# A change to a kernel

A Trainium2 kernel in raw Bass. Each change is traced through the code before it is run; then its result is given, and at the end why.

## The inputs

From the reference program:

~~~python
kernel_name = 'mk_adaln_d1_jaxref_r8_8e0eb6'
~~~

The reference program's inputs, by name, type and shape:

~~~text
L0_attn_x: float32 [8, 512, 128]
L0_attn_Wq: float32 [128, 128]
L0_attn_bq: float32 [128]
L0_attn_Wk: float32 [128, 128]
L0_attn_bk: float32 [128]
L0_attn_Wv: float32 [128, 128]
L0_attn_bv: float32 [128]
L0_attn_Wo: float32 [128, 128]
L0_attn_bo: float32 [128]
L0_attn_Wpk: float32 [128, 128]
L0_attn_bpk: float32 [128]
L0_attn_Wpq: float32 [128, 128]
L0_attn_bpq: float32 [128]
L0_attn_rel_emb: float32 [128, 128]
L0_ffn_gate_w: float32 [8, 128]
L0_ffn_expert_gate: float32 [8, 352, 128]
L0_ffn_expert_up: float32 [8, 352, 128]
L0_ffn_expert_down: float32 [8, 128, 352]
L0_ffn_shared_gate: float32 [352, 128]
L0_ffn_shared_up: float32 [352, 128]
L0_ffn_shared_down: float32 [128, 352]
L0_c: float32 [8, 128]
L0_wmod: float32 [128, 768]
~~~

## The kernel

This version passes the check below. Parts that the changes do not touch are left out, as marked.

~~~python
import numpy as np
import concourse.bass as bass
from concourse import mybir
from contextlib import ExitStack
F32 = mybir.dt.float32
BF16 = mybir.dt.bfloat16
ALU = mybir.AluOpType
ACT = mybir.ActivationFunctionType
AX = mybir.AxisListType
B, T, C = 8, 512, 128
H, D = 16, 8
P = 128
NB = T // P
R = P // D
NA = P // R
SPAN = 64
E, F = 8, 352
NE = E + 1
FC = [(0, 128), (128, 128), (256, 96)]
NF = len(FC)
SCALE = float(1.0 / np.sqrt(np.float32(D * 3)))
EPS = 1e-5
EW = 256
WIN = 256
SLOTS = 4
QUAD = 4
CHUNKS = NB * H // QUAD
C2P_SLOTS = 4
HG = 4
SEL = P // NB
VW = H * (D + 1) + SEL - D - 1
PARTS = (0, 0), (0, 1), (1, 0), (1, 1), (0, 2), (2, 0)
QK_ROWS = len(PARTS) * D
CONST = 64
ROWS = CONST + 9
TAB_V = (-48, -112)
TAB_W = 176
CHAIN = 96
FIRST_HEAD = 4
CHAIN_PREP = 1
def adaln_layer(nc, x, wq, wk, wv, wo, wpk, wpq, rel, rel_rev, cols, bv, gate_w, w_gate, w_up,
# ... lines 42 to 44 left out
    with ctx:
        def sb(name, shape, dt=F32):
            return ctx.enter_context(nc.sbuf_tensor(name, shape, dt))
        def sem(name):
            return ctx.enter_context(nc.semaphore(name))
        parts_dram = nc.dram_tensor("parts", [3, P, 2, T], BF16, kind="Internal").ap()
        ends_dram = nc.dram_tensor("end_parts", [3, 2 * H, 2, T], BF16, kind="Internal").ap()
        pk_dram = nc.dram_tensor("pk_parts", [3, P, P], BF16, kind="Internal").ap()
        skew_dram = nc.dram_tensor("c2p_windows", [H * NB * P * WIN + P], F32, kind="Internal")
        rows_dram = nc.dram_tensor("position_rows", [P, 2, EW], F32, kind="Internal")
# ... lines 55 to 68 left out
        eps_sb = sb("eps_sb", [P, 1])
        one_sb = sb("one_sb", [P, 1])
        fixed_sb = sb("fixed_sb", [ROWS, 3])
        spread_in = sb("spread_in", [QK_ROWS, P])
        spread_sb = sb("spread_sb", [QK_ROWS, P], BF16)
# ... lines 74 to 88 left out
        e_part = [p[0:2 * H, :, :] for p in part]
        q_rows = sb("q_rows", [ROWS, H, T], BF16)
        k_rows = [sb(f"k_rows{side}", [ROWS, H, T], BF16) for side in range(2)]
        gather_sb = sb("gather_sb", [P, SEL])
        win = sb("win", [P, SLOTS, NB, WIN])
# ... lines 94 to 121 left out
        ps = ctx.enter_context(nc.psum_tensor("ps", [P, 8, T], F32))
        ORDER = 0, 1, 2, 3
        def bank_of(h, n):
            return (h % 2) * NB if n == ORDER[0] else ORDER.index(n)
        PT0, XB, VB = 5, 7, 4
        RAW_BANK = XB, VB
        MEAN1, VAR1 = 1, 2
        loads, tabs, parts_out = sem("loads"), sem("tabs"), sem("parts_out")
        pk_out, pk_stacked, q_stacked = sem("pk_out"), sem("pk_stacked"), sem("q_stacked")
        fixed_loaded, rows_set = sem("fixed_loaded"), sem("rows_set")
        consts = sem("consts")
        setup_pe, setup_dve, setup_act = sem("setup_pe"), sem("setup_dve"), sem("setup_act")
        rows_out = sem("rows_out")
        chain, chain_prep, chain_setup, split_chain = (sem(n) for n in ("chain", "chain_prep", "chain_setup", "split_chain"))
# ... lines 136 to 139 left out
        qk_done, v_done, eq_done, ek_done = (sem(n) for n in ("qk_done", "v_done", "eq_done", "ek_done"))
# ... lines 141 to 154 left out
        LOADS = 20
        N_STACK = 2 * len(PARTS) + 12
        RAW_EXPERT = 4
        def raw_chunk(e, slot):
            return (e - RAW_EXPERT) * (NF + 1) + slot
        RAW_END = RAW_EXPERT + CHUNKS // (NF + 1)
        assert RAW_END <= NE
        def batches(eng, body):
            with eng.Fori(0, B - 1) as b:
                body(b, False)
            body(B - 1, True)
        block = ctx.enter_context(nc.Block())
        @block.sync
        def _(sp):
            sp.dma_start(fixed_sb[:, :], fixed).then_inc(fixed_loaded, 16)
            for dst, src in ((rel_sb[:, 0, :], rel), (rel_sb[:, 1, :], rel_rev), (cols_sb[:, :], cols),
                             (w_in[:, 3, :], wpk), (w_in[:, 4, :], wpq), (c_sb[:, :], c),
# ... lines 172 to 194 left out
            sp.wait_ge(pk_out, 16)
            for j, (iq, ik) in enumerate(PARTS):
                sp.dma_start(pk_rows[D * j:D * j + D, :, :],
                             pk_dram[ik].rearrange("(h d) s -> d h s", d=D)).then_inc(pk_stacked, 16)
            def load_window(h):
                sp.dma_start(win[:, h % SLOTS, :, :], bass.AP(skew_dram, h * NB * P * WIN, [[WIN, P], [P * WIN, NB], [1, WIN]])).then_inc(win_in[h % SLOTS], 16)
            def prepare(n):
# ... lines 202 to 214 left out
                sp.wait_ge(s_ps, n_heads)
                for j, (iq, ik) in enumerate(PARTS):
                    sp.dma_start(q_rows[D * j:D * j + D, :, :],
                                 parts_dram[iq, :, 0, :].rearrange("(h d) t -> d h t", d=D)).then_inc(q_stacked, 16)
                for j, (iq, ik) in enumerate(PARTS):
                    for rows in k_rows:
                        sp.dma_start(rows[D * j:D * j + D, :, :],
                                     parts_dram[ik, :, 1, :].rearrange("(h d) t -> d h t", d=D)).then_inc(stacked, 16)
                sp.wait_ge(e_parts, n1)
                for i in range(3):
                    sp.dma_start(ends_dram[i], e_part[i]).then_inc(parts_out, 16)
                for c in range(CHUNKS):
# ... lines 227 to 235 left out
                    if c < 3:
                        for side in range(2):
                            hs = slice(side * H, side * H + H)
                            for rows, r, col in ((q_rows, CONST + 3 * side + c, 0), (k_rows[side], CONST + 6 + c, 1)):
                                sp.dma_start(rows[r:r + 1, :, :],
                                             ends_dram[c, hs, col, :].rearrange("(o h) t -> o h t", o=1)).then_inc(stacked, 16)
                    if c == C2P_SLOTS + 1:
# ... lines 243 to 246 left out
                for k in range(C2P_SLOTS):
                    sp.wait_ge(c2p_out[k], c2p_waits[1])
            sp.wait_ge(rows_set, 3)
            prepare(0)
            for dst, src in ((wg_sb[:, :, :], w_gate), (wu_sb[:, :, :], w_up),
# ... lines 252 to 274 left out
        def _(pe):
            def mm(o, l, r_, start=True, stop=True):
                return pe.matmul(o, l, r_, start=start, stop=stop)
# ... lines 278 to 285 left out
            def expand_k(hn, bank):
                mm(ps[:, bank, :], spread_sb[:, :], k_rows[0][0:QK_ROWS, hn, :]).then_inc(xk_ps, 1)
            def prep_mean(n):
                pe.wait_ge(x_loaded, n * 16 + 16)
                mm(ps[:, MEAN1, :], ones_c[:, :], x_in[:, :]).then_inc(mean1, 1)
            def prep_var(n):
                pe.wait_ge(sq1s, n + 1)
                mm(ps[:, VAR1, :], ones_c[:, :], rstd1).then_inc(var1, 1)
            def prep_qk(n):
                pe.wait_ge(h1s, n + 1)
                mm(ps[:, XB, :], w_in[:, 0, :], hT[:, :]).then_inc(q_ps, 1)
                mm(ps[:, VB, :], w_in[:, 1, :], hT[:, :]).then_inc(k_ps, 1)
            def prep_v_ends(n):
                pe.wait_ge(qk_done, n + 1)
                for t in range(NB):
                    last = mm(ps[:, XB, t * P:(t + 1) * P], hT[:, t * P:(t + 1) * P], w_in[:, 2, :])
                last.then_inc(v_ps, 1)
                mm(ps[0:2 * H, VB, :], ends[:, 0, :], qk[:, 0, :]).then_inc(eq_ps, 1)
            def prep_ends_k(n):
                pe.wait_ge(v_done, n + 1)
                mm(ps[0:2 * H, XB, :], ends[:, 1, :], qk[:, 1, :]).then_inc(ek_ps, 1)
            def prep_raw(n, c):
                g, i = divmod(c, NB)
                if c == 0:
                    pe.wait_ge(q_stacked, n * (16 * len(PARTS)) + 16 * len(PARTS))
                    pe.wait_ge(ek_done, n + 1)
                elif c == 1:
                    pe.wait_ge(eq_done, n + 1)
                else:
                    pe.wait_ge(c2p_done, n * CHUNKS + c - 1)
                for j in range(QUAD):
                    h = g * QUAD + j
                    last = mm(ps[:, RAW_BANK[c % 2], j * P:(j + 1) * P], q_rows[0:QK_ROWS, h, i * P:(i + 1) * P],
                              pk_rows[:, h, :])
                last.then_inc(raw_ps, 1)
            def start_heads(n):
                pe.wait_ge(stacked, n * (16 * N_STACK) + 16 * N_STACK)
                pe.wait_ge(c2p_done, n * CHUNKS + CHUNKS)
                expand_k(0, XB)
            pe.wait_ge(setup_dve, 5)
            for stage in (prep_mean, prep_var, prep_qk, prep_v_ends, prep_ends_k):
                stage(0)
            pe.wait_ge(pk_stacked, 16 * len(PARTS))
            for c in range(CHUNKS):
                prep_raw(0, c)
            def scores_base(h, n, i, start, stop, keys=(0, P), side=None):
                j = (i + n) % NB
                side = side if side is not None else int(j > i)
                o = ps[:, bank_of(h, n), i * P + keys[0]:i * P + keys[1]]
                return mm(o, q_rows[:, h, i * P:(i + 1) * P], k_rows[side][:, h, j * P + keys[0]:j * P + keys[1]], start, stop)
            def scores_first(b, h):
                part = ps[:, bank_of(h, 0), :].rearrange("p (i k) -> p i k", i=NB)
                for i in range(NB):
                    scores_base(h, 0, i, i == 0, False, (0, SPAN), 0)
                    scores_base(h, 0, i, False, False, (SPAN, P), 1)
                pe.wait_ge(xk_done, b * H + h + 1)
                kx = k_exps[h % 2][:, :].rearrange("p (n k) -> p n k", n=NB)
                for q0 in (0, P // 2):
                    for a in range(NA):
                        side = int(a >= NA // 2)
                        v = q0 - R * a - TAB_V[side]
                        last = mm(part[q0:q0 + P // 2, :, R * a:R * a + R], tab[side][:, h, v:v + P // 2],
                                  kx[:, :, R * a:R * a + R], False, a == NA - 1)
                last.then_inc(s_ps, 1)
            def scores_rest(b, h):
                if h > 0:
                    pe.wait_ge(exp_done, b * (H * NB) + h * NB)
                kx = k_exps[h % 2][:, :].rearrange("p (n k) -> p n k", n=NB)
                for n in ORDER[1:]:
                    part = ps[:, bank_of(h, n), :].rearrange("p (i k) -> p i k", i=NB)
                    wrap = 0 if n == 3 else NB - 1
                    order = [i for i in range(NB) if i != wrap]
                    for i in order:
                        scores_base(h, n, i, i == order[0], False)
                    if n == 1:
                        for a in range(NA // 2):
                            ks, v = slice(R * a, R * a + R), SPAN - R * a - P - TAB_V[1]
                            mm(part[SPAN:P, 0:NB - 1, ks], tab[1][:, h, v:v + SPAN], kx[:, 1:NB, ks], False, False)
                    if n == 3:
                        for a in range(NA // 2, NA):
                            ks, v = slice(R * a, R * a + R), P - R * a - TAB_V[0]
                            mm(part[0:SPAN, 1:NB, ks], tab[0][:, h, v:v + SPAN], kx[:, 0:NB - 1, ks], False, False)
                    scores_base(h, n, wrap, False, True).then_inc(s_ps, 1)
            def transpose_probs(b, h, i):
                pe.wait_ge(exp_done, b * (H * NB) + h * NB + i + 1)
                if i >= 2:
                    pe.wait_ge(t_dve, b * (2 * H) + 2 * h + i - 1)
                elif h > 0:
                    pe.wait_ge(t_act, b * (2 * H) + 2 * (h - 1) + i + 1)
                for n in range(NB):
                    j = (i + n) % NB
                    last = pe.transpose(ps[:, PT0 + i % 2, j * P:(j + 1) * P], probs[:, h % 2, i, bank_of(h, n) - h % 2, :], id_sb[:, :])
                last.then_inc(t_ps, 1)
            def times_v(b, h):
                if h + 3 < H:
                    pe.wait_ge(xk_done, b * H + h + 4)
                elif h > 0:
                    pe.wait_ge(pv_copied, b * H + h)
                pe.wait_ge(t_dve, b * (2 * H) + 2 * h + 2)
                pe.wait_ge(t_act, b * (2 * H) + 2 * h + 2)
                for j in range(NB):
                    last = mm(ps[SEL * j:SEL * (j + 1), XB, :], v_sb[:, j, (D + 1) * h:(D + 1) * h + SEL], pT_sb[:, j, :])
                last.then_inc(pv_ps, 1)
            def sum_blocks(b, g):
                pe.wait_ge(pv_copied, b * H + (g + 1) * HG)
                for h in range(HG):
                    last = mm(ps[SEL * h:SEL * (h + 1), VB, :], gather_sb[:, :], pv_part[h][:, :])
                last.then_inc(sum_ps, 1)
            def transpose_context(b, g):
                pe.wait_ge(rows_copied, b * (H // HG) + g + 1)
                for i in range(NB):
                    last = pe.transpose(ps[:, VB, i * P:(i + 1) * P], ctx_rows[:, g % 2, i * P:(i + 1) * P], id_sb[:, :])
                last.then_inc(cq_ps, 1)
            def first_head(n):
                scores_first(n, 0)
                scores_rest(n, 0)
                pe.wait_ge(xk_done, n * H + 1)
                expand_k(1, XB)
            def second_head(n):
                scores_first(n, 1)
                pe.wait_ge(xk_done, n * H + 2)
                expand_k(2, XB)
            start_heads(0)
            pe.wait_ge(tabs, 16 * 2 * H)
            first_head(0)
            second_head(0)
            def body(b, last_batch):
                for h in range(1, H + 2):
                    if h < H:
                        scores_rest(b, h)
                    if h > HG and h % HG == 2 and h < H:
                        sum_blocks(b, h // HG - 1)
                    if h >= 2:
                        times_v(b, h - 2)
                    if h > HG and h % HG == 2:
                        transpose_context(b, h // HG - 1)
                    if h <= H:
                        transpose_probs(b, h - 1, 0)
                        transpose_probs(b, h - 1, 1)
                    if h < H - 1:
                        if h > HG and h % HG == 2:
                            pe.wait_ge(ctx_done, b * (H // HG) + h // HG)
                        scores_first(b, h + 1)
                    if h < H - 2:
                        if h >= 2:
                            pe.wait_ge(pv_copied, b * H + h - 1)
                        else:
                            pe.wait_ge(xk_done, b * H + h + 2)
                        expand_k(h + 2, XB)
                    if h <= H:
                        transpose_probs(b, h - 1, 2)
                        transpose_probs(b, h - 1, 3)
                    if not last_batch and h == H:
                        prep_mean(b + 1)
                if not last_batch:
                    prep_var(b + 1)
                sum_blocks(b, H // HG - 1)
                transpose_context(b, H // HG - 1)
                pe.wait_ge(ctx_done, (b + 1) * (H // HG))
                for i in range(NB):
                    last = pe.transpose(ps[:, PT0, i * P:(i + 1) * P], ctx_sb[:, i, :], id_sb[:, :])
                last.then_inc(ct_ps, 1)
                pe.wait_ge(ct_done, b + 1)
                mm(ps[:, PT0 + 1, :], w_in[:, 5, :], ctxT[:, :]).then_inc(wo_ps, 1)
                pe.wait_ge(x1_done, b + 1)
                mm(ps[:, PT0, :], ones_c[:, :], x1[:, :]).then_inc(mean2, 1)
                pe.wait_ge(sq2s, b + 1)
                mm(ps[:, PT0 + 1, :], ones_c[:, :], rstd2[:, :]).then_inc(var2, 1)
                pe.wait_ge(h2s, b + 1)
                for t in range(NB):
                    last = mm(ps[:, PT0, t * E:(t + 1) * E], h2[:, t * P:(t + 1) * P], gw_sb[:, :])
                last.then_inc(lg_ps, 1)
                preps = [] if last_batch else [prep_v_ends, prep_ends_k]
                def up(e):
                    for f, (f0, fn) in enumerate(FC):
                        u = e * NF + f
                        if u >= 2:
                            pe.wait_ge(hid_done, b * (NE * NF) + u - 1)
                        if not last_batch and RAW_EXPERT <= e < RAW_END:
                            prep_raw(b + 1, raw_chunk(e, f))
                        mm(ps[0:fn, u % 2, :], wg_sb[:, e, f0:f0 + fn], h2[:, :])
                        mm(ps[0:fn, 2 + u % 2, :], wu_sb[:, e, f0:f0 + fn], h2[:, :]).then_inc(gu_ps, 1)
                def down(e):
                    pe.wait_ge(hid_done, b * (NE * NF) + (e + 1) * NF)
                    if e >= 2:
                        pe.wait_ge(acc_done, b * NE + e - 1)
                    if e == 0:
                        pe.wait_ge(gate_in, b + 1)
                    for t in range(NB):
                        for f, (f0, fn) in enumerate(FC):
                            last = mm(ps[:, PT0 + e % 2, t * C:(t + 1) * C], hid[0:fn, (e % 2) * NF + f, t * P:(t + 1) * P],
                                      wd_sb[0:fn, e, f, :], f == 0, f == NF - 1)
                    last.then_inc(dn_ps, 1)
                pe.wait_ge(ffn_loads, 16 * 5)
                up(0)
                if not last_batch:
                    prep_qk(b + 1)
                for e in range(NE):
                    if not last_batch and e == NE - 2:
                        start_heads(b + 1)
                    if not last_batch and e == NE - 1:
                        pe.wait_ge(hid_done, (b + 1) * (NE * NF))
                        first_head(b + 1)
                    if e + 1 < NE:
                        up(e + 1)
                        if not last_batch and RAW_EXPERT <= e + 1 < RAW_END:
                            prep_raw(b + 1, raw_chunk(e + 1, NF))
                    down(e)
                    if e < len(preps):
                        preps[e](b + 1)
                if not last_batch:
                    second_head(b + 1)
                pe.wait_ge(acc_done, (b + 1) * NE)
                for t in range(NB):
                    last = pe.transpose(ps[:, PT0 + 1, t * P:(t + 1) * P], acc[:, t, :], id_sb[:, :])
                last.then_inc(at_ps, 1)
                pe.wait_ge(y_done, b + 1)
            batches(pe, body)
        @block.scalar
        def _(act):
            act.wait_ge(loads, 16 * LOADS)
            act.activation(mod_in[:, :], c_sb[:, :], ACT.Silu).then_inc(setup_act, 1)
            act.wait_ge(consts, 1)
            def square(n, cent, sq, xc, rstd):
                act.wait_ge(cent, n + 1)
                act.activation(rstd, xc, ACT.Square).then_inc(sq, 1)
            def log_var(n, var, done, rstd, bank):
                act.wait_ge(var, n + 1)
                act.activation(rstd, ps[:, bank, :], ACT.Ln, bias=eps_sb[:, 0:1]).then_inc(done, 1)
            def exp_half(n, done, rstd):
                act.wait_ge(done, n * 2 + 1)
                act.activation(rstd, rstd, ACT.Exp, scale=-0.5).then_inc(done, 1)
            square(0, cent1, sq1s, xc1, rstd1)
            log_var(0, var1, rstd1s, rstd1, VAR1)
            exp_half(0, rstd1s, rstd1)
            def copy_probs(b, h, i):
                act.wait_ge(t_ps, b * (H * NB) + h * NB + i + 1)
                act.activation(pT_sb[:, :, i * P:(i + 1) * P], ps[:, PT0 + i % 2, :].rearrange("p (n q) -> p n q", n=NB),
                               ACT.Copy).then_inc(t_act, 1)
            def copy_rows(b, g):
                act.wait_ge(sum_ps, b * (H // HG) + g + 1)
                act.activation(ctx_rows[:, g % 2, :], ps[:, VB, :], ACT.Copy).then_inc(rows_copied, 1)
            def exps(b, h):
                act.wait_ge(max_done, b * H + h + 1)
                for i in range(NB):
                    act.activation(probs[:, h % 2, i, :, :], ps[:, h % 2:h % 2 + NB, i * P:(i + 1) * P], ACT.Exp,
                                   bias=neg_max[:, h % 2, i:i + 1]).then_inc(exp_done, 1)
            exps(0, 0)
            def body(b, last_batch):
                for h in range(H + 2):
                    if h > HG and h % HG == 2:
                        copy_rows(b, h // HG - 1)
                    if h >= 2:
                        if (h - 2) % HG >= 2:
                            act.wait_ge(res_loaded, b * 16 + 16)
                        act.wait_ge(pv_ps, b * H + h - 1)
                        act.activation(pv_part[(h - 2) % HG][:, :], ps[:, XB, :], ACT.Copy).then_inc(pv_copied, 1)
                    if 0 < h < H:
                        exps(b, h)
                    if 1 <= h <= H:
                        copy_probs(b, h - 1, 2)
                        copy_probs(b, h - 1, 3)
                    if not last_batch and h == H:
                        square(b + 1, cent1, sq1s, xc1, rstd1)
                copy_rows(b, H // HG - 1)
                if not last_batch:
                    log_var(b + 1, var1, rstd1s, rstd1, VAR1)
                square(b, cent2, sq2s, xc2[:, :], rstd2[:, :])
                log_var(b, var2, rstd2s, rstd2[:, :], PT0 + 1)
                exp_half(b, rstd2s, rstd2[:, :])
                if not last_batch:
                    exp_half(b + 1, rstd1s, rstd1)
                act.wait_ge(gate_in, b + 1)
                act.activation(gp[:, :, :], gl[:, :, :], ACT.Exp).then_inc(gate_exp, 1)
                def silu(e):
                    for f, (f0, fn) in enumerate(FC):
                        u = e * NF + f
                        act.wait_ge(gu_ps, b * (NE * NF) + u + 1)
                        if u >= 2:
                            act.wait_ge(hid_done, b * (NE * NF) + u - 1)
                        act.activation(sg[0:fn, u % 2, :], ps[0:fn, u % 2, :], ACT.Silu).then_inc(silu_done, 1)
                silu(0)
                for e in range(NE):
                    if e + 1 < NE:
                        silu(e + 1)
                if not last_batch:
                    act.wait_ge(dn_ps, (b + 1) * NE)
                    exps(b + 1, 0)
            batches(act, body)
        @block.gpsimd
        def _(pool):
            pool.memset(one_sb[:, :], 1.0)
            pool.wait_ge(fixed_loaded, 16)
            for i in range(2):
                pool.tensor_copy(k_rows[i][:, :, :], fixed_sb[:, 1 + i:2 + i].unsqueeze(2).to_broadcast([ROWS, H, T])).then_inc(rows_set, 1)
            one_b = one_sb[:, :].unsqueeze(2).to_broadcast([P, 2, T])
            def split(parts, src, rest, n, before, done_sem):
                for i in range(3):
                    value = src if i == 0 else rest
                    ins = pool.tensor_tensor(parts[i], value, one_b[0:value.shape[0]], ALU.mult)
                    if i == 2:
                        ins.then_inc(done_sem, 1)
                        pool.wait_ge(done_sem, n + 1)
                        return
                    ins.then_inc(split_chain, 1)
                    pool.wait_ge(split_chain, n * 8 + before + 2 * i + 1)
                    pool.tensor_tensor(rest, value, parts[i], ALU.subtract).then_inc(split_chain, 1)
                    pool.wait_ge(split_chain, n * 8 + before + 2 * i + 2)
            def split_batch(n):
                pool.wait_ge(h1s, n + 1)
                pool.wait_ge(qk_done, n + 1)
                if not isinstance(n, int):
                    pool.wait_ge(parts_out, n * 96)
                split([p[:, :, :] for p in part], qk[:, :, :], norm1[:, :, :], n, 0, qk_parts)
                pool.wait_ge(eq_done, n + 1)
                pool.wait_ge(ek_done, n + 1)
                pool.wait_ge(parts_out, n * 96 + 48)
                split(e_part, ends_qk, ends_qk, n, 4, e_parts)
            pool.wait_ge(rows_set, 3)
            split_batch(0)
            with pool.Fori(1, B) as n:
                split_batch(n)
        @block.vector
        def _(dve):
            dve.wait_ge(fixed_loaded, 16)
            dve.tensor_copy(q_rows[:, :, :], fixed_sb[:, 0:1].unsqueeze(2).to_broadcast([ROWS, H, T])).then_inc(rows_set, 1)
            dve.memset(ones_c[:, :], 1.0 / C)
            dve.memset(v_sb[:, :, :], 1.0)
            dve.memset(win[:, :, :, :], 0.0).then_inc(win_zero, 1)
            dve.memset(eps_sb[:, :], EPS).then_inc(consts, 1)
            dve.wait_ge(loads, 16 * LOADS)
            dve.tensor_copy(spread_sb[:, :], spread_in[:, :]).then_inc(consts, 1)
            done = [0]
            def link_setup(ins):
                done[0] += 1
                ins.then_inc(chain_setup, 1)
                dve.wait_ge(chain_setup, done[0])
            dve.wait_ge(setup_pe, 1)
            link_setup(dve.tensor_copy(mods[:, :, :].rearrange("p b i -> p i b"),
                                 ps[:, 0, 0:6 * B].rearrange("p (i b) -> p i b", i=6)))
            for i in (1, 4):
                link_setup(dve.tensor_scalar(mods[:, :, i], mods[:, :, i], 1.0, None, ALU.add))
            for i in (2, 5):
                g = mods[:, :, i]
                link_setup(dve.tensor_scalar(mod_t[:, :, 0], g, 0.0, 2.0, ALU.is_ge, ALU.mult))
                link_setup(dve.tensor_scalar(mod_t[:, :, 0], mod_t[:, :, 0], 1.0, None, ALU.subtract))
                link_setup(dve.scalar_tensor_tensor(mod_t[:, :, 1], g, -1.0, g, ALU.mult, ALU.max))
                link_setup(dve.tensor_scalar(mod_t[:, :, 1], mod_t[:, :, 1], 0.25, None, ALU.max))
                link_setup(dve.tensor_tensor(g, mod_t[:, :, 0], mod_t[:, :, 1], ALU.mult))
            link_setup(dve.tensor_copy(mod_next[:, :], mods[:, 0, :]))
            dve.wait_ge(setup_pe, 3)
            for k, col in enumerate((2, 3)):
                link_setup(dve.tensor_scalar(pos[:, k, :], ps[:, 1 + k, 0:P], cols_sb[:, col:col + 1], None, ALU.add))
            end = [[pos[:, 0, 0:1], pos[:, 0, P - 1:P]], [pos[:, 1, P - 1:P], pos[:, 1, 0:1]]]
            for k, scale in enumerate((1.0, SCALE)):
                for side in range(2):
                    dve.tensor_scalar(ends[:, k, side * H:(side + 1) * H], own_sb[:, :], end[k][side], scale,
                                      ALU.mult, ALU.mult)
            lead = EW // 2 - SPAN + 1
            for side in range(2):
                row = ext[:, side, :]
                link_setup(dve.tensor_scalar(row[:, lead:lead + P], pos[:, 1, :], end[1][side], None, ALU.subtract))
                dve.tensor_copy(row[:, 0:lead], row[:, lead:lead + 1].to_broadcast([P, lead])).then_inc(setup_dve, 1)
                dve.tensor_copy(row[:, lead + P:EW], row[:, lead + P - 1:lead + P].to_broadcast([P, EW - lead - P])).then_inc(setup_dve, 1)
            link_setup(dve.tensor_copy(mod_t[:, 0, 0:1], end[0][1]))
            link_setup(dve.tensor_scalar(pos[:, 0, :], pos[:, 0, :], mod_t[:, 0, 0:1], None, ALU.subtract))
            rest = xc2[:, 0:P]
            for i in range(3):
                value = pos[:, 0, :] if i == 0 else rest
                if i < 2:
                    link_setup(dve.tensor_copy(pk_part[:, i, :], value))
                    link_setup(dve.tensor_tensor(rest, value, pk_part[:, i, :], ALU.subtract))
                else:
                    dve.tensor_copy(pk_part[:, i, :], value).then_inc(setup_dve, 1)
            pchain = [0]
            def step(ins, n):
                pchain[0] += 1
                ins.then_inc(chain_prep, 1)
                dve.wait_ge(chain_prep, n * CHAIN_PREP + pchain[0])
            def prep_centre(n):
                pchain[0] = 0
                dve.wait_ge(mean1, n + 1)
                dve.tensor_tensor(xc1, x_in[:, :], ps[:, MEAN1, :], ALU.subtract).then_inc(cent1, 1)
            def prep_norm(n):
                dve.wait_ge(rstd1s, n * 2 + 2)
                step(dve.tensor_tensor(xc1, xc1, rstd1, ALU.mult), n)
                dve.tensor_scalar(hT[:, :], xc1, mod_next[:, 1:2], mod_next[:, 0:1], ALU.mult, ALU.add).then_inc(h1s, 1)
            def prep_qk(n):
                dve.wait_ge(q_ps, n + 1)
                dve.tensor_scalar(qk[:, 0, :], ps[:, XB, :], cols_sb[:, 0:1], SCALE, ALU.add, ALU.mult)
                dve.wait_ge(k_ps, n + 1)
                dve.tensor_scalar(qk[:, 1, :], ps[:, VB, :], cols_sb[:, 1:2], None, ALU.add).then_inc(qk_done, 1)
            def prep_v_ends(n):
                dve.wait_ge(v_ps, n + 1)
                dve.tensor_tensor(v_heads[:, :, :, 0:D],
                                  ps[:, XB, :].rearrange("p (n h d) -> p n h d", n=NB, h=H),
                                  bv_sb[:, :].rearrange("p (h d) -> p h d", h=H).unsqueeze(1).to_broadcast([P, NB, H, D]),
                                  ALU.add).then_inc(v_done, 1)
                dve.wait_ge(eq_ps, n + 1)
                dve.tensor_copy(ends_qk[:, 0, :], ps[0:2 * H, VB, :]).then_inc(eq_done, 1)
            def prep_ends_k(n):
                dve.wait_ge(ek_ps, n + 1)
                dve.tensor_copy(ends_qk[:, 1, :], ps[0:2 * H, XB, :]).then_inc(ek_done, 1)
            place_b = place_sb[:, :].unsqueeze(1).to_broadcast([P, T // R, R])
            def expand_k(n, h, bank):
                dve.wait_ge(xk_ps, n * H + h + 1)
                dve.tensor_tensor(k_exps[h % 2][:, :].rearrange("p (a r) -> p a r", r=R),
                                  ps[:, bank, :].rearrange("p (a r) -> p a r", r=R), place_b, ALU.mult).then_inc(xk_done, 1)
            def make_c2p(n, c):
                dve.wait_ge(raw_ps, n * CHUNKS + c + 1)
                if not isinstance(n, int) or c >= C2P_SLOTS:
                    dve.wait_ge(c2p_out[c % C2P_SLOTS], n * (16 * CHUNKS // C2P_SLOTS) + (c // C2P_SLOTS) * 16)
                for j in range(QUAD):
                    row = ps[:, RAW_BANK[c % 2], j * P:(j + 1) * P]
                    last = dve.scalar_tensor_tensor(c2p[:, c % C2P_SLOTS, j, :], mask_sb[:, :], row[:, 0:1], row,
                                                    ALU.mult, ALU.add)
                last.then_inc(c2p_done, 1)
            prep_centre(0)
            prep_norm(0)
            prep_qk(0)
            prep_v_ends(0)
            prep_ends_k(0)
            assert pchain[0] == CHAIN_PREP, pchain
            for c in range(CHUNKS):
                make_c2p(0, c)
            expand_k(0, 0, XB)
            at = [0, 0]
            def signal(ins):
                at[1] += 1
                ins.then_inc(chain, 1)
                return at[1]
            def wait_for(number):
                dve.wait_ge(chain, at[0] * CHAIN + number)
            def link(ins):
                wait_for(signal(ins))
            def max_of(b, h, n):
                dve.wait_ge(s_ps, b * (H * NB) + h * NB + ORDER.index(n) + 1)
                return dve.tensor_reduce(mx[:, h % 2, n, :], part_n(h, n), AX.X, ALU.max)
            def part_n(h, n):
                return ps[:, bank_of(h, n), :].rearrange("p (i k) -> p i k", i=NB)
            def first_add(b, h):
                dve.wait_ge(win_in[h % SLOTS], b * (16 * H // SLOTS) + 16 * (h // SLOTS) + 16)
                dve.wait_ge(s_ps, b * (H * NB) + h * NB + 1)
                return signal(dve.tensor_tensor(part_n(h, 0), part_n(h, 0), win[:, h % SLOTS, :, SPAN:SPAN + P], ALU.add))
            def head_max(b, h):
                w = win[:, h % SLOTS, :, :]
                dve.wait_ge(s_ps, b * (H * NB) + h * NB + ORDER.index(1) + 1)
                part = part_n(h, 1)[:, 0:NB - 1, 0:SPAN]
                added1 = signal(dve.tensor_tensor(part, part, w[:, 0:NB - 1, SPAN + P:WIN], ALU.add))
                max_of(b, h, 2)
                dve.wait_ge(s_ps, b * (H * NB) + h * NB + ORDER.index(3) + 1)
                part = part_n(h, 3)[:, 1:NB, SPAN:P]
                added3 = signal(dve.tensor_tensor(part, part, w[:, 1:NB, 0:SPAN], ALU.add))
                wait_for(added1)
                max_of(b, h, 1)
                wait_for(added3)
                link(max_of(b, h, 3))
                dve.tensor_reduce(neg_max[:, h % 2, :], mx[:, h % 2, :, :].rearrange("p n i -> p i n"), AX.X, ALU.max,
                                  negate=True).then_inc(max_done, 1)
            def first_head(b):
                wait_for(first_add(b, 0))
                max_of(b, 0, 0)
                head_max(b, 0)
                expand_k(b, 1, XB)
            first_head(0)
            assert at[1] == FIRST_HEAD
            def body(b, last_batch):
                at[:] = b, FIRST_HEAD
                link(dve.tensor_copy(mod_cur[:, :], mods[:, bass.ds(b, 1), :].rearrange("p a i -> p (a i)")))
                def copy_probs(h, i):
                    dve.wait_ge(t_ps, b * (H * NB) + h * NB + i + 1)
                    dve.tensor_copy(pT_sb[:, :, i * P:(i + 1) * P],
                                    ps[:, PT0 + i % 2, :].rearrange("p (n q) -> p n q", n=NB)).then_inc(t_dve, 1)
                def context(g):
                    dve.wait_ge(cq_ps, b * (H // HG) + g + 1)
                    v = ps[:, VB, :].rearrange("p (i h d) -> p i h d", i=NB, h=HG)
                    link(dve.reciprocal(rsum[:, :, :], v[:, :, :, D]))
                    dve.tensor_tensor(ctx_sb[:, :, g * HG * D:(g + 1) * HG * D].rearrange("p i (h d) -> p i h d", h=HG),
                                      v[:, :, :, 0:D], rsum[:, :, :].unsqueeze(3).to_broadcast([P, NB, HG, D]),
                                      ALU.mult).then_inc(ctx_done, 1)
                for h in range(H + 1):
                    if 0 < h < H:
                        head_max(b, h)
                    if h > HG and h % HG == 2:
                        context(h // HG - 1)
                    if h > 0:
                        copy_probs(h - 1, 0)
                        copy_probs(h - 1, 1)
                    if h < H - 1:
                        added = first_add(b, h + 1)
                    if h < H - 2:
                        expand_k(b, h + 2, XB)
                    if h < H - 1:
                        wait_for(added)
                        max_of(b, h + 1, 0)
                if not last_batch:
                    link(dve.tensor_copy(mod_next[:, :], mods[:, bass.ds(b + 1, 1), :].rearrange("p a i -> p (a i)")))
                    prep_centre(b + 1)
                context(H // HG - 1)
                n = b + 1
                dve.wait_ge(ct_ps, b + 1)
                dve.tensor_copy(ctxT[:, :], ps[:, PT0, :]).then_inc(ct_done, 1)
                dve.wait_ge(wo_ps, b + 1)
                link(dve.tensor_scalar(x1[:, :], ps[:, PT0 + 1, :], cols_sb[:, 4:5], mod_cur[:, 2:3], ALU.add, ALU.mult))
                dve.wait_ge(res_loaded, b * 16 + 16)
                dve.tensor_tensor(x1[:, :], x1[:, :], x_res[:, :], ALU.add).then_inc(x1_done, 1)
                dve.wait_ge(x1_done, b + 1)
                dve.wait_ge(mean2, b + 1)
                dve.tensor_tensor(xc2[:, :], x1[:, :], ps[:, PT0, :], ALU.subtract).then_inc(cent2, 1)
                dve.wait_ge(rstd2s, b * 2 + 2)
                link(dve.tensor_tensor(xc2[:, :], xc2[:, :], rstd2[:, :], ALU.mult))
                dve.tensor_scalar(h2[:, :], xc2[:, :], mod_cur[:, 4:5], mod_cur[:, 3:4], ALU.mult, ALU.add).then_inc(h2s, 1)
                if not last_batch:
                    prep_norm(n)
                def hidden(e, chunks=range(NF)):
                    for f in chunks:
                        fn = FC[f][1]
                        u = e * NF + f
                        if not last_batch and RAW_EXPERT <= e < RAW_END:
                            make_c2p(n, raw_chunk(e, f))
                        dve.wait_ge(silu_done, b * (NE * NF) + u + 1)
                        if e >= 2:
                            dve.wait_ge(dn_ps, b * NE + e - 1)
                        dve.tensor_tensor(hid[0:fn, (e % 2) * NF + f, :], sg[0:fn, u % 2, :], ps[0:fn, 2 + u % 2, :],
                                          ALU.mult).then_inc(hid_done, 1)
                    if not last_batch and RAW_EXPERT <= e < RAW_END:
                        make_c2p(n, raw_chunk(e, NF))
                def add_expert(e):
                    dve.wait_ge(dn_ps, b * NE + e + 1)
                    if e > 0:
                        dve.wait_ge(acc_done, b * NE + e)
# ... lines 817 to 825 left out
                def wide_(a):
                    return a.unsqueeze(2).to_broadcast([P, NB, E])
                idx = index_sb[:, :].unsqueeze(1).to_broadcast([P, NB, E])
                dve.wait_ge(lg_ps, b + 1)
                link(dve.tensor_copy(g1[:, :, :], ps[:, PT0, 0:NB * E].rearrange("p (n e) -> p n e", e=E)))
# ... lines 831 to 873 left out
def shape_constants():
    r = np.arange(P)
    q, row = np.arange(QK_ROWS), np.arange(ROWS)
    key_parts = [k for _, k in PARTS]
    first = np.array([k not in key_parts[:j] for j, k in enumerate(key_parts)])
    return {
        "ident": np.eye(P, dtype=np.float32),
# ... lines 881 to 889 left out
def kernel(**inputs):
# ... lines 891 to 912 left out
    ins = [nc.dram_tensor("in_" + k, v.shape, F32, kind="ExternalInput").ap() for k, v in arrays.items()]
    out = nc.dram_tensor("out", [B, C, T], F32, kind="ExternalOutput").ap()
# ... lines 915 to 918 left out
~~~

## The check

Each version is built for the chip and then run in the instruction-level simulator with its race detector on. The run must end, and the outputs must be finite and agree with the reference within bounds. A version can fail by a data race, a semaphore race, a deadlock, NaN or inf, wrong values, a read of memory that it has not written, or a refusal by the build. The simulator fills memory that was never written with NaN and refuses most reads of bytes that still belong to an earlier tile.

## Change 1, to the kernel above

~~~diff
--- before.py
+++ after.py
@@ -503,6 +503,8 @@
             batches(pe, body)
         @block.scalar
         def _(act):
+            act.wait_ge(fixed_loaded, 16)
+            act.activation(k_rows[1][:, :, :], fixed_sb[:, 2:3].unsqueeze(2).to_broadcast([ROWS, H, T]), ACT.Copy).then_inc(rows_set, 1)
             act.wait_ge(loads, 16 * LOADS)
             act.activation(mod_in[:, :], c_sb[:, :], ACT.Silu).then_inc(setup_act, 1)
             act.wait_ge(consts, 1)
@@ -575,9 +577,6 @@
         @block.gpsimd
         def _(pool):
             pool.memset(one_sb[:, :], 1.0)
-            pool.wait_ge(fixed_loaded, 16)
-            for i in range(2):
-                pool.tensor_copy(k_rows[i][:, :, :], fixed_sb[:, 1 + i:2 + i].unsqueeze(2).to_broadcast([ROWS, H, T])).then_inc(rows_set, 1)
             one_b = one_sb[:, :].unsqueeze(2).to_broadcast([P, 2, T])
             def split(parts, src, rest, n, before, done_sem):
                 for i in range(3):
@@ -601,18 +600,18 @@
                 pool.wait_ge(ek_done, n + 1)
                 pool.wait_ge(parts_out, n * 96 + 48)
                 split(e_part, ends_qk, ends_qk, n, 4, e_parts)
-            pool.wait_ge(rows_set, 3)
             split_batch(0)
             with pool.Fori(1, B) as n:
                 split_batch(n)
         @block.vector
         def _(dve):
-            dve.wait_ge(fixed_loaded, 16)
-            dve.tensor_copy(q_rows[:, :, :], fixed_sb[:, 0:1].unsqueeze(2).to_broadcast([ROWS, H, T])).then_inc(rows_set, 1)
             dve.memset(ones_c[:, :], 1.0 / C)
             dve.memset(v_sb[:, :, :], 1.0)
             dve.memset(win[:, :, :, :], 0.0).then_inc(win_zero, 1)
             dve.memset(eps_sb[:, :], EPS).then_inc(consts, 1)
+            dve.wait_ge(fixed_loaded, 16)
+            for i, rows in enumerate((q_rows, k_rows[0])):
+                dve.tensor_copy(rows[:, :, :], fixed_sb[:, i:i + 1].unsqueeze(2).to_broadcast([ROWS, H, T])).then_inc(rows_set, 1)
             dve.wait_ge(loads, 16 * LOADS)
             dve.tensor_copy(spread_sb[:, :], spread_in[:, :]).then_inc(consts, 1)
             done = [0]
~~~

### Trace

1. The diff, hunk by hunk.
- Scalar queue: gains a wait on `fixed_loaded` and an ACT.Copy of `fixed_sb[:, 2:3]` into `k_rows[1]`, with +1 on `rows_set`.
- Pool head: loses `pool.wait_ge(fixed_loaded, 16)` and both `tensor_copy` fills with their `rows_set` increments. `memset(one_sb)` stays.
- Pool before `split_batch(0)`: loses `pool.wait_ge(rows_set, 3)`.
- Vector queue: the `q_rows` fill moves below four memsets, and `k_rows[0]` joins it; each adds +1 on `rows_set`.

2. Does `rows_set` still reach 3? Scalar contributes 1, and the Vector loop over `(q_rows, k_rows[0])` contributes 2, so the total is 3. The remaining printed waiter is Sync's `sp.wait_ge(rows_set, 3)` before `prepare(0)`. Three is the final total, so no subset of increments can meet it early. The count is sound.

3. Are the columns and shapes kept? The old fills used column 0 for `q_rows`, 1 for `k_rows[0]` and 2 for `k_rows[1]`. The new loop takes `fixed_sb[:, i:i + 1]` with i=0 for `q_rows` and i=1 for `k_rows[0]`; Scalar takes 2:3. Each output is [73, 16, 512] bf16 in SBUF, 8192 elements per partition, below ScalarE's 64K free limit. ACT.Copy with SBUF operands and a bf16 output is ordinary there. Values are unchanged.

4. Can the new Scalar wait block? `fixed_loaded` rises by 16 from Sync's first DMA, which precedes every Sync wait. Scalar then proceeds to `loads` and Silu. Vector's wait on the same semaphore follows `win_zero` and the first `consts` increment, so those signals come no later than before. No cycle appears.

5. Are the fills ordered with later DMA writes and PE reads? Sync writes `q_rows[D*j...]` and both `k_rows` only inside `prepare`, after `rows_set` 3. PE reads `q_rows` in `prep_raw` after `q_stacked`, and `k_rows[0]` in `expand_k` after `stacked`. Both counters are raised by DMAs issued behind that wait, so every fill is complete by then.

6. The removed Pool block carried waits. What else did they order? The Pool queue starts with `pool.memset(one_sb[:, :], 1.0)`, which has no `then_inc`. Its reader is in `split`: `pool.tensor_tensor(parts[i], value, one_b[0:value.shape[0]], ALU.mult)`, where `one_b` is a broadcast view of `one_sb`.

7. Before the change, the two Pool fills stood after the memset and raised `rows_set`; Pool then waited for 3. That total needed both Pool fills complete, and they follow the memset in the same queue. Thus a Pool-raised semaphore stood between the memset and the multiply.

8. After the change, the Pool sequence for n=0 is: memset, wait `h1s` 1, wait `qk_done` 1, multiply reading `one_sb`. Since n is an int, the `parts_out` wait is skipped. Does either wait cover the memset? `h1s` is raised by Vector in `prep_norm`, and `qk_done` by Vector in `prep_qk`. Their ancestors are `rstd1s`, `mean1`, `q_ps`, `k_ps`, `loads` and setup signals from PE, Vector, Scalar and Sync. Pool's first increment anywhere is `split_chain`, attached to that multiply itself. No path leads from the memset's completion to the read.

9. Does queue order suffice? The Trainium skill's GPSIMD page says completion gates only what waits on an instruction's semaphore and does not hold back the next Pool instruction. Here each core reads ones it wrote itself, partition p to partition p, so the page's cross-core hazard does not strictly apply, and real values would probably be 1.0. A detector that needs a semaphore edge still has none. The kernel's own style matches that need: in `split` each dependent Pool pair, on equal partitions too, is separated by `pool.wait_ge(split_chain, ...)`, and Vector uses `link` likewise.

10. Other same-engine neighbours. Vector's fills write buffers that no adjacent Vector instruction reads, and `spread_sb` is separate. Scalar's Silu reads `c_sb`, not `k_rows[1]`. Neither place creates a conflict.

11. Weighing: counts, columns, deadlock and DMA ordering hold. The one fault is the unsignalled write of `one_sb` followed by Pool's first multiply, met in `split_batch(0)` on every schedule. The forecast is a data race report on `one_sb`; the remaining doubt is whether the detector accepts Pool's queue order on equal partitions.

Verdict before the run: it fails with a data race (chance of passing: 20 in 100).

### Result

The version failed with a data race.

~~~text
RaceCondition: Single-core race (core 0)
READ(one_sb) without proper synchronization with prior op WRITE(one_sb) which is Pool instruction #5, but this READ is only synchronized with Pool instructions through #4.
Prior Instruction I-4883 :  PL Memset out=[dt.float32@one_sb_set:[[1, 128], [1, 1]]] mode=Const constant=1065353216 
Current Instruction I-4886 :  PL TensorTensor wait:S[qk_done]>=1 out=[dt.bfloat16@part0_set:[[1024, 128], [1, 1024]]] in=[dt.float32@qk_set:[[1024, 128], [1, 1024]], dt.float32@one_sb_set:[[1, 128], [0, 2], [0, 512]]] op=AluOpType.mult  update:S[split_chain]++1
~~~

## Trying a fix

Steps 6 to 8 found it: Pool #5 is the `one_sb` memset, I-4886 the first multiply in `split`, and synchronization through #4 stops one short. The memset needs a signalled path; on Vector, `h1s` supplies it without disturbing the totals of `rows_set` or `split_chain`.

~~~diff
--- before.py
+++ after.py
@@ -577,5 +577,4 @@
         @block.gpsimd
         def _(pool):
-            pool.memset(one_sb[:, :], 1.0)
             one_b = one_sb[:, :].unsqueeze(2).to_broadcast([P, 2, T])
             def split(parts, src, rest, n, before, done_sem):
@@ -606,4 +605,5 @@
         @block.vector
         def _(dve):
+            dve.memset(one_sb[:, :], 1.0)
             dve.memset(ones_c[:, :], 1.0 / C)
             dve.memset(v_sb[:, :, :], 1.0)
~~~

Vector now writes `one_sb` ahead of `prep_norm`, whose last instruction raises `h1s`; Pool waits for `h1s` before every multiply. The unsignalled `ones_c` memset already relies on later Vector increments in the same way. No count changes, and the three fills stay where the change put them. The remaining risk is a left-out reader of `one_sb`, or a second race that the first report hid; both look unlikely. Chance of passing: 90 in 100.

The patched version passed the check.

The run confirms that `h1s`, raised by Vector after the moved memset, orders Pool's first multiply; no second fault showed, and the patched version was not run on a chip. The patch cures the reported fault with a real cross-engine order. It moves the memset from Pool to the head of Vector's queue. An increment on the Pool memset, with a Pool wait that counts it, would be another place to mend; it was not run.

## Why change 1 failed

The deciding rule is the message's: program order on Pool does not count as synchronisation between a write and a later read of the same bytes. Before the change, both Pool fills stood after the memset and raised `rows_set`, and `pool.wait_ge(rows_set, 3)` needed both, which covered the memset too.

On a chip the objection looks confined to the checker. Both operands start at partition 0, so each core reads only partitions it wrote, and the Trainium skill's GPSIMD page says a core starts the next instruction after its own share; the hazard it measures needs a different core. Not run.

The trace in hindsight. The forecast was right, by the right cause. Steps 6 to 8 decided it and hold. Step 11's doubt whether the detector accepts queue order on equal partitions is settled: it does not, as step 9 expected. Step 5 leans on `prepare`, whose body is partly left out, though the quoted DMA lines are printed.

To carry over. When a change deletes a semaphore wait, list every earlier write that the wait covered, with or without an increment of its own, those on the same queue included, and check that each later access to those bytes behind the wait still has an order.
